# Ordering of the down-projection weight split against the tensor engine's matmuls in the final FFN phase

A Trainium2 kernel in raw Bass, reviewed for correctness before it was run.

## The reference

~~~python
import numpy as np
import jax
import jax.numpy as jnp
def _softmax(x, axis=-1):
    return jax.nn.softmax(x, axis=axis)
def _gelu(x):
    return jax.nn.gelu(x, approximate=True)
def _silu(x):
    return jax.nn.silu(x)
def _sigmoid(x):
    return jax.nn.sigmoid(x)
def _layernorm(x, axis=-1, eps=1e-05):
    m = jnp.mean(x, axis=axis, keepdims=True)
    v = jnp.var(x, axis=axis, keepdims=True)
    return (x - m) / jnp.sqrt(v + eps)
def _scatter_add(tgt, idx, src, axis=0):
    return tgt.at[idx].add(src)
def _segment_sum(src, seg, n):
    return jax.ops.segment_sum(src, seg, n)
kernel_name = 'mk_xattn_ffn_d2_seqx_r8_440429'
def setup_inputs(seed: int=0):
    np.random.seed(seed)
    _w = jnp.asarray
    def _rec_inputs():
        import jax
        import jax.numpy as jnp
        _rk = jax.random.key(seed)
        x = -0.000125 + 0.9999 * jax.random.normal(jax.random.fold_in(_rk, 1), (32, 64, 512), jnp.float32)
        _lenS = 64 - jax.random.randint(jax.random.fold_in(_rk, 7), (32,), 0, max(1, 64 // 4) + 1, jnp.int32)
        _lenS2 = 64 - jax.random.randint(jax.random.fold_in(_rk, 8), (32,), 0, max(1, 64 // 4) + 1, jnp.int32)
        _ctx_4096P = jax.random.normal(jax.random.fold_in(_rk, 11), (32, 16, 512), jnp.float32)
        _ctx_4096c = jax.random.dirichlet(jax.random.fold_in(_rk, 511), 0.3 * jnp.ones((16,), jnp.float32), (32, 64))
        _ctx_4096t = jnp.einsum('bsk,bkd->bsd', _ctx_4096c, _ctx_4096P)
        _ctx_4096t = _ctx_4096t * jax.lax.rsqrt(jnp.mean(jnp.square(_ctx_4096t)) + 1e-12) * 0.953939
        ctx_4096 = -1.52775e-05 + 0.999936 * (_ctx_4096t + 0.3 * jax.random.normal(jax.random.fold_in(_rk, 611), (32, 64, 512), jnp.float32))
        return (x, ctx_4096)
    x, ctx_4096 = _rec_inputs()
    def _L0_xattn_setup():
        import jax, jax.numpy as jnp
        import numpy as np
        NUM_HEADS = 8
        def _proj(W, b, x):
            return jnp.einsum('oi,bil->bol', W, x) + b[:, None]
        key = jax.random.key(seed)
        ks = jax.random.split(key, 11)
        B, D, L = (16, 64, 512)
        s = 1.0 / np.sqrt(D).astype(np.float32)
        return {'x_query': jax.random.normal(ks[0], (B, D, L), jnp.float32), 'x_key': jax.random.normal(ks[1], (B, D, L), jnp.float32), 'x_value': jax.random.normal(ks[2], (B, D, L), jnp.float32), 'Wq': jax.random.normal(ks[3], (D, D), jnp.float32) * s, 'bq': jax.random.normal(ks[4], (D,), jnp.float32) * 0.01, 'Wk': jax.random.normal(ks[5], (D, D), jnp.float32) * s, 'bk': jax.random.normal(ks[6], (D,), jnp.float32) * 0.01, 'Wv': jax.random.normal(ks[7], (D, D), jnp.float32) * s, 'bv': jax.random.normal(ks[8], (D,), jnp.float32) * 0.01, 'Wo': jax.random.normal(ks[9], (D, D), jnp.float32) * s, 'bo': jax.random.normal(ks[10], (D,), jnp.float32) * 0.01}
    _L0_xattn_all = _L0_xattn_setup()
    _L0_xattn_in = {k: v for k, v in _L0_xattn_all.items() if k in ('Wq', 'bq', 'Wk', 'bk', 'Wv', 'bv', 'Wo', 'bo')}
    del _L0_xattn_all
    def _L0_ffn_setup():
        import jax, jax.numpy as jnp
        import numpy as np
        TOP_K = 2
        key = jax.random.key(seed)
        k0, k1, k2 = jax.random.split(key, 3)
        B, S, D, H, E = (4, 256, 512, 512, 8)
        sc = 1.0 / np.sqrt(D).astype(np.float32)
        x = jax.random.normal(k0, (B, S, D), dtype=jnp.float32)
        W_gate = jax.random.normal(k1, (D, E), dtype=jnp.float32) * sc
        b_gate = jnp.zeros((E,), dtype=jnp.float32)
        W_e = jax.random.normal(k2, (E, D, H), dtype=jnp.float32) * sc
        b_e = jnp.zeros((E, H), dtype=jnp.float32)
        return {'x': x, 'W_gate': W_gate, 'b_gate': b_gate, 'W_e': W_e, 'b_e': b_e}
    _L0_ffn_all = _L0_ffn_setup()
    _L0_ffn_in = {k: v for k, v in _L0_ffn_all.items() if k in ('W_gate', 'b_gate', 'W_e', 'b_e')}
    del _L0_ffn_all
    def _L1_xattn_setup():
        import jax, jax.numpy as jnp
        import numpy as np
        EMBED = 512
        HEADS = 32
        GROUP = 4
        KV_HEADS = HEADS // GROUP
        HEAD_DIM = EMBED // HEADS
        B, S = (2, 256)
        key = jax.random.key(seed)
        ks = jax.random.split(key, 7)
        scale = 0.02
        return {'queries': jax.random.normal(ks[0], (B, S, EMBED), dtype=jnp.float32), 'keys': jax.random.normal(ks[1], (B, S, EMBED), dtype=jnp.float32), 'values': jax.random.normal(ks[2], (B, S, EMBED), dtype=jnp.float32), 'Wq': jax.random.normal(ks[3], (EMBED, EMBED), dtype=jnp.float32) * scale, 'Wk': jax.random.normal(ks[4], (EMBED, KV_HEADS * HEAD_DIM), dtype=jnp.float32) * scale, 'Wv': jax.random.normal(ks[5], (EMBED, KV_HEADS * HEAD_DIM), dtype=jnp.float32) * scale, 'Wo': jax.random.normal(ks[6], (EMBED, EMBED), dtype=jnp.float32) * scale}
    _L1_xattn_all = _L1_xattn_setup()
    _L1_xattn_in = {k: v for k, v in _L1_xattn_all.items() if k in ('Wq', 'Wk', 'Wv', 'Wo')}
    del _L1_xattn_all
    def _L1_ffn_setup():
        import jax, jax.numpy as jnp
        import numpy as np
        HIDDEN = 512
        INTER = 1376
        BATCH, SEQ = (2, 256)
        key = jax.random.key(seed)
        ks = jax.random.split(key, 7)
        s_h = 1.0 / np.sqrt(HIDDEN)
        s_i = 1.0 / np.sqrt(INTER)
        return {'hidden_states': jax.random.normal(ks[0], (BATCH, SEQ, HIDDEN), dtype=jnp.float32), 'w_gate': jax.random.uniform(ks[1], (INTER, HIDDEN), jnp.float32, -s_h, s_h), 'b_gate': jax.random.uniform(ks[2], (INTER,), jnp.float32, -s_h, s_h), 'w_up': jax.random.uniform(ks[3], (INTER, HIDDEN), jnp.float32, -s_h, s_h), 'b_up': jax.random.uniform(ks[4], (INTER,), jnp.float32, -s_h, s_h), 'w_down': jax.random.uniform(ks[5], (HIDDEN, INTER), jnp.float32, -s_i, s_i), 'b_down': jax.random.uniform(ks[6], (HIDDEN,), jnp.float32, -s_i, s_i)}
    _L1_ffn_all = _L1_ffn_setup()
    _L1_ffn_in = {k: v for k, v in _L1_ffn_all.items() if k in ('w_gate', 'b_gate', 'w_up', 'b_up', 'w_down', 'b_down')}
    del _L1_ffn_all
    return {'x': x, 'ctx_4096': ctx_4096, 'L0_xattn_Wq': _L0_xattn_in['Wq'], 'L0_xattn_bq': _L0_xattn_in['bq'], 'L0_xattn_Wk': _L0_xattn_in['Wk'], 'L0_xattn_bk': _L0_xattn_in['bk'], 'L0_xattn_Wv': _L0_xattn_in['Wv'], 'L0_xattn_bv': _L0_xattn_in['bv'], 'L0_xattn_Wo': _L0_xattn_in['Wo'], 'L0_xattn_bo': _L0_xattn_in['bo'], 'L0_ffn_W_gate': _L0_ffn_in['W_gate'], 'L0_ffn_b_gate': _L0_ffn_in['b_gate'], 'L0_ffn_W_e': _L0_ffn_in['W_e'], 'L0_ffn_b_e': _L0_ffn_in['b_e'], 'L1_xattn_Wq': _L1_xattn_in['Wq'], 'L1_xattn_Wk': _L1_xattn_in['Wk'], 'L1_xattn_Wv': _L1_xattn_in['Wv'], 'L1_xattn_Wo': _L1_xattn_in['Wo'], 'L1_ffn_w_gate': _L1_ffn_in['w_gate'], 'L1_ffn_b_gate': _L1_ffn_in['b_gate'], 'L1_ffn_w_up': _L1_ffn_in['w_up'], 'L1_ffn_b_up': _L1_ffn_in['b_up'], 'L1_ffn_w_down': _L1_ffn_in['w_down'], 'L1_ffn_b_down': _L1_ffn_in['b_down']}
def reference(x, ctx_4096, L0_xattn_Wq, L0_xattn_bq, L0_xattn_Wk, L0_xattn_bk, L0_xattn_Wv, L0_xattn_bv, L0_xattn_Wo, L0_xattn_bo, L0_ffn_W_gate, L0_ffn_b_gate, L0_ffn_W_e, L0_ffn_b_e, L1_xattn_Wq, L1_xattn_Wk, L1_xattn_Wv, L1_xattn_Wo, L1_ffn_w_gate, L1_ffn_b_gate, L1_ffn_w_up, L1_ffn_b_up, L1_ffn_w_down, L1_ffn_b_down):
    import jax
    import jax.numpy as jnp
    def _L0_xattn_ref(x_query, x_key, x_value, Wq, bq, Wk, bk, Wv, bv, Wo, bo):
        import jax, jax.numpy as jnp
        import numpy as np
        NUM_HEADS = 8
        def _proj(W, b, x):
            return jnp.einsum('oi,bil->bol', W, x) + b[:, None]
        B, D, L = x_query.shape
        h = NUM_HEADS
        Lh = L // h
        q = _proj(Wq, bq, x_query)
        k = _proj(Wk, bk, x_key)
        v = _proj(Wv, bv, x_value)
        qh = q.reshape(B, D, h, Lh).transpose(2, 0, 1, 3)
        kh = k.reshape(B, D, h, Lh).transpose(2, 0, 1, 3)
        vh = v.reshape(B, D, h, Lh).transpose(2, 0, 1, 3)
        scale = 1.0 / jnp.sqrt(jnp.asarray(Lh, x_query.dtype))
        scores = jnp.einsum('hbdk,hbek->hbde', qh, kh) * scale
        p = jax.nn.softmax(scores, axis=-1)
        xh = jnp.einsum('hbde,hbek->hbdk', p, vh)
        x = xh.transpose(1, 2, 0, 3).reshape(B, D, L)
        return _proj(Wo, bo, x)
    def _L0_ffn_ref(x, W_gate, b_gate, W_e, b_e):
        import jax, jax.numpy as jnp
        import numpy as np
        TOP_K = 2
        logits = x @ W_gate + b_gate
        _, top_idx = jax.lax.top_k(logits, TOP_K)
        y_all = jax.nn.relu(jnp.einsum('bsd,edh->bseh', x, W_e) + b_e)
        y = jnp.take_along_axis(y_all, top_idx[..., None], axis=2)
        return y.mean(axis=2)
    def _L1_xattn_ref(queries, keys, values, Wq, Wk, Wv, Wo):
        import jax, jax.numpy as jnp
        import numpy as np
        EMBED = 512
        HEADS = 32
        GROUP = 4
        KV_HEADS = HEADS // GROUP
        HEAD_DIM = EMBED // HEADS
        B, S = (2, 256)
        b, s, _ = queries.shape
        q = (queries @ Wq).reshape(b, s, KV_HEADS, GROUP, HEAD_DIM)
        k = (keys @ Wk).reshape(b, s, KV_HEADS, HEAD_DIM)
        v = (values @ Wv).reshape(b, s, KV_HEADS, HEAD_DIM)
        scale = 1.0 / jnp.sqrt(jnp.asarray(HEAD_DIM, dtype=q.dtype))
        scores = jnp.einsum('bqhgd,bkhd->bhgqk', q, k) * scale
        attn = jax.nn.softmax(scores, axis=-1)
        out = jnp.einsum('bhgqk,bkhd->bqhgd', attn, v)
        out = out.reshape(b, s, EMBED)
        return out @ Wo
    def _L1_ffn_ref(hidden_states, w_gate, b_gate, w_up, b_up, w_down, b_down):
        import jax, jax.numpy as jnp
        import numpy as np
        HIDDEN = 512
        INTER = 1376
        BATCH, SEQ = (2, 256)
        gate = jax.nn.silu(jnp.einsum('bsh,ih->bsi', hidden_states, w_gate) + b_gate)
        up = jnp.einsum('bsh,ih->bsi', hidden_states, w_up) + b_up
        return jnp.einsum('bsi,hi->bsh', gate * up, w_down) + b_down
    x = x + _L0_xattn_ref(_layernorm(x, axis=-1), ctx_4096, ctx_4096, L0_xattn_Wq, L0_xattn_bq, L0_xattn_Wk, L0_xattn_bk, L0_xattn_Wv, L0_xattn_bv, L0_xattn_Wo, L0_xattn_bo)
    x = x + _L0_ffn_ref(_layernorm(x, axis=-1), L0_ffn_W_gate, L0_ffn_b_gate, L0_ffn_W_e, L0_ffn_b_e)
    x = x + _L1_xattn_ref(_layernorm(x, axis=-1), ctx_4096, ctx_4096, L1_xattn_Wq, L1_xattn_Wk, L1_xattn_Wv, L1_xattn_Wo)
    x = x + _L1_ffn_ref(_layernorm(x, axis=-1), L1_ffn_w_gate, L1_ffn_b_gate, L1_ffn_w_up, L1_ffn_b_up, L1_ffn_w_down, L1_ffn_b_down)
    return x
_drawn_inputs = setup_inputs
def setup_inputs(seed=0):
    import zlib
    import numpy as np
    out = dict(_drawn_inputs(seed))
    spreads = {'L0_ffn_b_gate': (0.0, 0.1), 'L0_ffn_b_e': (0.0, 0.1)}
    factors = {'L0_xattn_bq': 4.033,
     'L0_xattn_bk': 2.949,
     'L0_xattn_bv': 4.588,
     'L0_xattn_bo': 6.045,
     'L1_xattn_Wq': 8.0,
     'L1_xattn_Wk': 8.0,
     'L1_ffn_b_gate': 8.0,
     'L1_ffn_b_up': 8.0,
     'L1_ffn_b_down': 4.284}
    for name, (base, spread) in spreads.items():
        noise = np.random.default_rng([zlib.crc32(name.encode()), seed]).standard_normal(out[name].shape)
        drawn = base * np.exp(spread * noise) if base else spread * noise
        out[name] = jnp.asarray(drawn.astype(out[name].dtype))
    for name, factor in factors.items():
        out[name] = (out[name] * factor).astype(out[name].dtype)
    return out
~~~

## The kernel before

This version failed with a data race:

~~~text
RaceCondition: Single-core race (core 0)
READ(d_down_lo) without proper synchronization with prior op WRITE(d_down_lo) which is Pool instruction #404, but this READ is only synchronized with Pool instructions through #403.
Prior Instruction I-6388 :  PL TensorTensor wait:S[d_down_hi_made]>=11 out=[dt.float32r@d_down_lo_set+5120:[[5632, 96], [1, 512]]] in=[dt.float32@d_stage_set:[[1024, 96], [1, 512]], dt.float32@d_down_hi_set+5120:[[5632, 96], [1, 512]]] op=AluOpType.subtract  update:S[d_down_lo_made]++1
Current Instruction I-7214 :  PE Matmult out=[dt.float32@d_pdown0_set:[[512, 128], [1, 512]]] in=[dt.float32r@d_down_lo_set+5120:[[5632, 96], [1, 512]], dt.float32r@d_hid_hi_set:[[1024, 96], [1, 128]]] start_tensor_calc=False stop_tensor_calc=False tile_size=(128, 128) tile_position=(0, 0) 
~~~

Parts that the change does not touch are left out, as marked.

~~~python
import concourse.bass as bass
from concourse import mybir
from contextlib import ExitStack
F32 = mybir.dt.float32
F32R = mybir.dt.float32r
BF16 = mybir.dt.bfloat16
I32 = mybir.dt.int32
U32 = mybir.dt.uint32
ALU = mybir.AluOpType
ACT = mybir.ActivationFunctionType
AX = mybir.AxisListType
P = 128
BATCH, SEQ, DIM = 32, 64, 512
TILES = BATCH * SEQ // P
KD = DIM // P
EPS = 1e-5
H0 = 8
LH = DIM // H0
SCALE0 = LH ** -0.5
EXPERTS = 8
EW = KD * DIM
REGION = BATCH * SEQ + P
BLOCKS = 2 * TILES + EXPERTS - 1
KVH, GROUP, HD = 8, 4, 16
SCALE1 = HD ** -0.5
INTER = 1376
NI = -(-INTER // P)
TG = 4
# ... lines 29 to 56 left out
class Ctx:
# ... lines 58 to 60 left out
    def sb(self, name, shape, dt=F32):
        return self.stack.enter_context(self.nc.sbuf_tensor(self.prefix + name, shape, dt))
    def pb(self, name):
        return self.stack.enter_context(self.nc.psum_tensor(self.prefix + name, [P, 512], F32))
    def sem(self, name):
        self.sems.append(self.stack.enter_context(self.nc.semaphore(self.prefix + name)))
# ... lines 67 to 79 left out
def layer0_phase(nc, shared, a):
    with ExitStack() as stack:
# ... lines 82 to 116 left out
        po = stack.enter_context(nc.psum_tensor("a_po", [P, 2, 512], F32))
        N_CONST = 13
# ... lines 119 to 316 left out
        def _(dve):
# ... lines 318 to 383 left out
            CHOOSE_STEPS, PLACE_STEPS = 10, 5
# ... lines 385 to 498 left out
GUC = 2 * KD * INTER // TILES
def layer1_phase(nc, shared, a):
    with ExitStack() as stack:
# ... lines 502 to 530 left out
        N_CONST = 6
# ... lines 532 to 741 left out
                dve.tensor_tensor(x_in[:, p, :], x_in[:, p, :], y_in[:, p, 1, :], ALU.add).then_inc(x2_ready, 1)
                after(dve, (x2_ready, t + 1), tick=dve_tick)
                dve.bn_stats(stats[:, p, :], x_in[:, p, :]).then_inc(stat_step, 1)
                after(dve, (stat_step, t + 1), tick=dve_tick)
                dve.bn_aggr(mv[:, p, :], stats[:, p, :]).then_inc(mv_ready, 1)
            def keep_low_x(t, p):
                after(dve, (xhi_kept, t + 1), (q_made, t - 1), tick=dve_tick)
                dve.tensor_tensor(xT_lo[:, p, :], pg[:, :], xT_hi[:, p, :].bitcast(F32), ALU.subtract).then_inc(xlo_kept, 1)
            def keep_values(t, p):
                after(dve, (kt_kept, t + 1), (o_made, 4 * t - 4), tick=dve_tick)
                for r in range(2):
                    for b in range(2):
                        made = pg[64 * b:64 * b + 64, P:2 * P].rearrange("p (j r d) -> p j r d", j=4, r=2)
                        dve.tensor_copy(values[64 * r:64 * r + 64, p, b, :, r, 0:HD], made[:, :, r, :]).then_inc(v_kept, 1)
            def shift_scores(i):
                def stage_(t, p):
                    n = 4 * t + i
                    after(dve, (s_made, n + 1), tick=dve_tick)
                    rows = ps[i % 2][:, :].rearrange("p (h e) -> p h e", h=KVH)
                    dve.tensor_reduce(smax[:, i % 2, :], rows, AX.X, ALU.max).then_inc(max_step, 1)
                    after(dve, (max_step, n + 1), (pt_made, n - 1), tick=dve_tick)
                    peak = smax[:, i % 2, :].rearrange("p (h x) -> p h x", x=1).to_broadcast([P, KVH, 64])
                    dve.tensor_tensor(score[:, i % 2, :].rearrange("p (h e) -> p h e", h=KVH), rows, peak, ALU.subtract).then_inc(s_shifted, 1)
                return stage_
            def keep_attn(b):
                def stage_(t, p):
                    n = 2 * t + b
                    after(dve, (o_made, 4 * t + 2 * b + 2), tick=dve_tick)
                    heads = po[b][:, 0:272].rearrange("p (c h d) -> p c h d", c=2, h=KVH)
                    dve.reciprocal(rsum[:, b, :, :, :], heads[:, :, :, HD:HD + 1]).then_inc(sum_step, 1)
                    after(dve, (sum_step, n + 1), (at_made, t - 1), tick=dve_tick)
                    dve.tensor_tensor(attn[:, p, 256 * b:256 * b + 256].rearrange("p (c h d) -> p c h d", c=2, h=KVH), heads[:, :, :, 0:HD],
                                      rsum[:, b, :, :, :].to_broadcast([P, 2, KVH, HD]), ALU.mult).then_inc(o_kept, 1)
                return stage_
            def keep_low_attn(t, p):
                after(dve, (ahi_kept, t + 1), (w_made, t - 1), tick=dve_tick)
                order = "p (g b q) -> p b g q"
                dve.tensor_tensor(aT_lo[:, p, :].rearrange(order, g=GROUP, b=2), pg[:, :].rearrange("p (b g q) -> p b g q", b=2, g=GROUP),
                                  aT_hi[:, p, :].bitcast(F32).rearrange(order, g=GROUP, b=2), ALU.subtract).then_inc(alo_kept, 1)
            def add_attn(t, p):
                after(dve, (w_made, t + 1), (x2_loaded[p], slot_full(t, p)), tick=dve_tick)
                dve.tensor_tensor(x_out[:, p, :], ph[:, :], x_out[:, p, :], ALU.add).then_inc(x3_ready, 1)
                after(dve, (x3_ready, t + 1), (rs3_ready, t - 1), tick=dve_tick)
                dve.bn_stats(stats3[:, p, :], x_out[:, p, :]).then_inc(stat3_step, 1)
                after(dve, (stat3_step, t + 1), tick=dve_tick)
                dve.bn_aggr(mv3[:, p, :], stats3[:, p, :]).then_inc(mv3_ready, 1)
            pipelined(dve, TILES, [(shift_scores(0), 3), (shift_scores(1), 3), (keep_low_attn, 4), (shift_scores(2), 3), (add_second, 1),
                                   (shift_scores(3), 3), (add_attn, 4), (keep_values, 2), (keep_attn(0), 3), (keep_low_x, 2), (keep_attn(1), 3)])
def ffn_phase(nc, shared, a, out):
    TOK, GROUPS, LAST = TG * P, TILES // TG, NI - 1
    with ExitStack() as stack:
        c = Ctx(nc, stack, "d_")
        sb, pb, sem = c.sb, c.pb, c.sem
        down_hi, down_lo = sb("down_hi", [P, NI, DIM], F32R), sb("down_lo", [P, NI, DIM], F32R)
        ident = sb("ident", [P, P])
        b_gate, b_up, minus_gate, b_down = sb("b_gate", [P, NI]), sb("b_up", [P, NI]), sb("minus_gate", [P, NI]), sb("b_down", [P, DIM])
        stage, n_in, x_res = sb("stage", [P, 2, DIM]), sb("n_in", [P, TG, DIM]), sb("x_res", [P, TG, DIM])
        nT_hi, nT_lo = sb("nT_hi", [P, KD, TOK], F32R), sb("nT_lo", [P, KD, TOK], F32R)
        expo, hid = sb("expo", [P, 2, TOK]), sb("hid", [P, 2, TOK])
        hid_hi, hid_lo = sb("hid_hi", [P, 2, TOK], F32R), sb("hid_lo", [P, 2, TOK], F32R)
        pgate, pup = [pb(f"pgate{i}") for i in range(2)], [pb(f"pup{i}") for i in range(2)]
        pdown = [pb(f"pdown{i}") for i in range(TG)]
        tbank = (pgate[1], pup[1])
        names = ("zeroed ident_made bias_loaded minus_made down_hi_made down_lo_made t_made nhi_kept nlo_kept gate_made up_made "
                 "expo_made expo_step gated hid_made hi_made lo_made down_done res_biased y_ready")
        (zeroed, ident_made, bias_loaded, minus_made, down_hi_made, down_lo_made, t_made, nhi_kept, nlo_kept, gate_made, up_made,
         expo_made, expo_step, gated, hid_made, hi_made, lo_made, down_done, res_biased, y_ready) = (sem(n) for n in names.split())
        n_loaded, res_loaded, stored = ([sem(f"{n}{i}") for i in range(TG)] for n in ("n_loaded", "res_loaded", "stored"))
        down_loaded = [sem(f"down_loaded{i}") for i in range(2)]
        sp_tick, act_tick, pool_tick, pe_tick, dve_tick = (sem(e + "_tick") for e in ("sp", "act", "pool", "pe", "dve"))
        stack.callback(c.clear)
        block = stack.enter_context(nc.Block())
        out_v = out.rearrange("(t b) s d -> t (b s) d", b=2)
        gu_hi, gu_lo = shared["gu_hi"], shared["gu_lo"]
        def width(i):
            return min(P, INTER - P * i)
        def read_before(g, i):
            return NI * g + i - (1 if i else 0)
        @block.sync
        def _(sp):
            def load(g):
                for n in range(TG):
                    after(sp, (t_made, TG * (g - 1) + n + 1), tick=sp_tick)
                    sp.dma_start(n_in[:, n, :], shared["n3"][TG * g + n, :, :]).then_inc(n_loaded[n], 16)
            def load_residual(g):
                for n in range(TG):
                    after(sp, (stored[n], 16 * g), tick=sp_tick)
                    sp.dma_start(x_res[:, n, :], shared["x3"][TG * g + n, :, :]).then_inc(res_loaded[n], 16)
            load(0)
            for buf, b in ((b_gate, "b_gate"), (b_up, "b_up")):
                sp.dma_start(buf[:, 0:LAST], a[b + "_main"]).then_inc(bias_loaded, 16)
                sp.dma_start(buf[0:width(LAST), LAST:NI], a[b + "_rest"]).then_inc(bias_loaded, 16)
            sp.dma_start(b_down[:, :], a["b_down"].partition_broadcast(P)).then_inc(bias_loaded, 16)
            for i in range(NI):
                if i >= 2:
                    sp.wait_ge(down_lo_made, i - 1)
                sp.dma_start(stage[0:width(i), i % 2, :], a["w_down"][P * i:P * i + width(i), :]).then_inc(down_loaded[i % 2], 16)
            load_residual(0)
            with sp.Fori(1, GROUPS) as g:
                load(g)
                load_residual(g)
        @block.gpsimd
        def _(pool):
            identity(pool, ident, zeroed, ident_made)
            pool.wait_ge(bias_loaded, 80)
            pool.tensor_scalar(minus_gate[:, 0:LAST], b_gate[:, 0:LAST], -1.0, None, ALU.mult).then_inc(minus_made, 1)
            pool.wait_ge(minus_made, 1)
            pool.tensor_scalar(minus_gate[0:width(LAST), LAST:NI], b_gate[0:width(LAST), LAST:NI], -1.0, None, ALU.mult).then_inc(minus_made, 1)
            for i in range(NI):
                pool.wait_ge(down_hi_made, i + 1)
                w = width(i)
                pool.tensor_tensor(down_lo[0:w, i, :], stage[0:w, i % 2, :], down_hi[0:w, i, :].bitcast(F32), ALU.subtract).then_inc(down_lo_made, 1)
            def group(g):
                for n in range(TG):
                    after(pool, (res_loaded[n], 16 * g + 16), tick=pool_tick)
                    pool.tensor_tensor(x_res[:, n, :], x_res[:, n, :], b_down[:, :], ALU.add).then_inc(res_biased, 1)
                for n in range(TG):
                    after(pool, (y_ready, TG * g + n + 1), tick=pool_tick)
                    pool.dma_start(out_v[TG * g + n, :, :], x_res[:, n, :]).then_inc(stored[n], 16)
            pool.wait_ge(minus_made, 2)
            with pool.Fori(0, GROUPS) as g:
                group(g)
            for n in range(TG):
                pool.wait_ge(stored[n], 16 * GROUPS)
        @block.scalar
        def _(act):
            act.wait_ge(minus_made, 2)
            def keep_high_n(g, n):
                after(act, (t_made, TG * g + n + 1), tick=act_tick)
                act.activation(nT_hi[:, :, P * n:P * n + P], tbank[n % 2][:, :].rearrange("p (k n) -> p k n", k=KD), ACT.Copy).then_inc(nhi_kept, 1)
            def exponent(g, i):
                w = width(i)
                after(act, (gate_made, NI * g + i + 1), (gated, read_before(g, i)), tick=act_tick)
                act.activation(expo[0:w, i % 2, :], pgate[i % 2][0:w, :], ACT.Exp, scale=-1.0, bias=minus_gate[0:w, i:i + 1]).then_inc(expo_made, 1)
            def keep_high(g, i):
                w = width(i)
                after(act, (hid_made, NI * g + i + 1), (down_done, read_before(g, i)), tick=act_tick)
                act.activation(hid_hi[0:w, i % 2, :], hid[0:w, i % 2, :], ACT.Copy).then_inc(hi_made, 1)
            def group(g):
                keep_high_n(g, 0)
                keep_high_n(g, 1)
                if not isinstance(g, int):
                    keep_high(g - 1, LAST)
                keep_high_n(g, 2)
                keep_high_n(g, 3)
                for i in range(NI):
                    if isinstance(g, int):
                        w = width(i)
                        act.wait_ge(down_loaded[i % 2], 16 * (i // 2 + 1))
                        act.activation(down_hi[0:w, i, :], stage[0:w, i % 2, :], ACT.Copy).then_inc(down_hi_made, 1)
                    exponent(g, i)
                    if i:
                        keep_high(g, i - 1)
            group(0)
            with act.Fori(1, GROUPS) as g:
                group(g)
            keep_high(GROUPS - 1, LAST)
        @block.tensor
        def _(pe):
            pe.wait_ge(ident_made, 1)
            def transpose_n(g, n):
                free = (nlo_kept, TG * g + n - 1) if n >= 2 else ((gated, hid_made)[n], NI * g - 1)
                after(pe, (n_loaded[n], 16 * g + 16), free, tick=pe_tick)
                for k in range(KD):
                    mm = pe.transpose(tbank[n % 2][:, P * k:P * k + P], n_in[:, n, P * k:P * k + P], ident[:, :])
                mm.then_inc(t_made, 1)
            def product(g, i, which, bank, read, made):
                w = width(i)
                after(pe, (read, read_before(g, i)), tick=pe_tick)
                for k in range(KD):
                    cols = slice((which * KD + k) * INTER + P * i, (which * KD + k) * INTER + P * i + w)
                    pe.matmul(bank[0:w, :], gu_hi[:, cols], nT_hi[:, k, :], start=k == 0, stop=False)
                    pe.matmul(bank[0:w, :], gu_hi[:, cols], nT_lo[:, k, :], start=False, stop=False)
                    mm = pe.matmul(bank[0:w, :], gu_lo[:, cols], nT_hi[:, k, :], start=False, stop=k == KD - 1)
                mm.then_inc(made, 1)
            def down(g, i):
                w = width(i)
                after(pe, (hi_made, NI * g + i + 1), (lo_made, NI * g + i + 1), tick=pe_tick)
                if isinstance(g, int) and g == 0:
                    pe.wait_ge(down_lo_made, i + 1)
                for n in range(TG):
                    if i == 0:
                        after(pe, (y_ready, TG * (g - 1) + n + 1), tick=pe_tick)
                    hi, lo = hid_hi[0:w, i % 2, P * n:P * n + P], hid_lo[0:w, i % 2, P * n:P * n + P]
                    pe.matmul(pdown[n][:, :], hi, down_hi[0:w, i, :], start=i == 0, stop=False)
                    pe.matmul(pdown[n][:, :], hi, down_lo[0:w, i, :], start=False, stop=False)
                    mm = pe.matmul(pdown[n][:, :], lo, down_hi[0:w, i, :], start=False, stop=i == LAST)
                mm.then_inc(down_done, 1)
            def group(g):
                for n in range(TG):
                    transpose_n(g, n)
                if not isinstance(g, int):
                    down(g - 1, LAST)
                after(pe, (nlo_kept, TG * g + TG), tick=pe_tick)
                for i in range(NI):
                    product(g, i, 0, pgate[i % 2], gated, gate_made)
                    product(g, i, 1, pup[i % 2], hid_made, up_made)
                    if i:
                        down(g, i - 1)
            group(0)
            with pe.Fori(1, GROUPS) as g:
                group(g)
            down(GROUPS - 1, LAST)
        @block.vector
        def _(dve):
            dve.wait_ge(minus_made, 2)
            def keep_low_n(g, n):
                after(dve, (nhi_kept, TG * g + n + 1), tick=dve_tick)
                cols = slice(P * n, P * n + P)
                dve.tensor_tensor(nT_lo[:, :, cols], tbank[n % 2][:, :].rearrange("p (k n) -> p k n", k=KD), nT_hi[:, :, cols].bitcast(F32),
                                  ALU.subtract).then_inc(nlo_kept, 1)
            def activate(g, i):
                w, n = width(i), NI * g + i
                e, h = expo[0:w, i % 2, :], hid[0:w, i % 2, :]
                after(dve, (expo_made, n + 1), tick=dve_tick)
                dve.tensor_scalar(e, e, 1.0, None, ALU.add).then_inc(expo_step, 1)
                after(dve, (expo_step, 2 * n + 1), tick=dve_tick)
                dve.reciprocal(e, e).then_inc(expo_step, 1)
                after(dve, (expo_step, 2 * n + 2), (hi_made, read_before(g, i)), (lo_made, read_before(g, i)), tick=dve_tick)
                dve.scalar_tensor_tensor(h, pgate[i % 2][0:w, :], b_gate[0:w, i:i + 1], e, ALU.add, ALU.mult).then_inc(gated, 1)
                after(dve, (gated, n + 1), (up_made, n + 1), tick=dve_tick)
                dve.scalar_tensor_tensor(h, pup[i % 2][0:w, :], b_up[0:w, i:i + 1], h, ALU.add, ALU.mult).then_inc(hid_made, 1)
            def keep_low(g, i):
                w = width(i)
                after(dve, (hi_made, NI * g + i + 1), (down_done, read_before(g, i)), tick=dve_tick)
                dve.tensor_tensor(hid_lo[0:w, i % 2, :], hid[0:w, i % 2, :], hid_hi[0:w, i % 2, :].bitcast(F32), ALU.subtract).then_inc(lo_made, 1)
            def finish(g):
                after(dve, (down_done, NI * g + NI), tick=dve_tick)
                for n in range(TG):
                    after(dve, (res_biased, TG * g + n + 1), tick=dve_tick)
                    dve.tensor_tensor(x_res[:, n, :], pdown[n][:, :], x_res[:, n, :], ALU.add).then_inc(y_ready, 1)
            def group(g):
                keep_low_n(g, 0)
                keep_low_n(g, 1)
                if not isinstance(g, int):
                    keep_low(g - 1, LAST)
                keep_low_n(g, 2)
                keep_low_n(g, 3)
                if not isinstance(g, int):
                    finish(g - 1)
                for i in range(NI):
                    activate(g, i)
                    keep_low(g, i) if i < LAST else None
            group(0)
            with dve.Fori(1, GROUPS) as g:
                group(g)
            keep_low(GROUPS - 1, LAST)
            finish(GROUPS - 1)
def build(nc, a, out, phases=4):
    with ExitStack() as stack:
        def sb(name, shape, dt=F32):
            return stack.enter_context(nc.sbuf_tensor(name, shape, dt))
        def dram(name, shape):
            return nc.dram_tensor(name, shape, F32, kind="Internal").ap()
        shared = {
            "xs": dram("expert_rows", [EXPERTS * REGION, DIM]), "ys": dram("expert_results", [BLOCKS * P, DIM]),
            "x1": dram("x_after_attention0", [TILES, P, DIM]), "x3": dram("x_after_attention1", [TILES, P, DIM]),
            "n3": dram("norm_after_attention1", [TILES, P, DIM]),
            "last": sb("last", [P, 1]), "table": sb("table", [P, 2, BLOCKS], I32), "y_at": sb("y_at", [P, 2 * TILES], I32),
        }
        shared["x2"] = dram("x_after_experts", [TILES, P, DIM])
        with ExitStack() as moe:
            shared["w_hi"] = moe.enter_context(nc.sbuf_tensor("expert_w_hi", [P, EXPERTS * EW], F32R))
            shared["w_lo"] = moe.enter_context(nc.sbuf_tensor("expert_w_lo", [P, EXPERTS * EW], F32R))
            layer0_phase(nc, shared, {k: a[v] for k, v in dict(
                x="x", ctx="ctx_4096", Wq="L0_xattn_Wq", bq="L0_xattn_bq", Wk="L0_xattn_Wk", bk="L0_xattn_bk",
                Wv="L0_xattn_Wv", bv="L0_xattn_bv", Wo="L0_xattn_Wo", bo="L0_xattn_bo",
                W_gate="L0_ffn_W_gate", b_gate="L0_ffn_b_gate", W_e="L0_ffn_W_e").items()})
            if phases < 2:
                return
            expert_phase(nc, shared, a["L0_ffn_b_e"])
        if phases < 3:
            return
        shared["gu_hi"] = sb("gate_up_hi", [P, 2 * KD * INTER], F32R)
        shared["gu_lo"] = sb("gate_up_lo", [P, 2 * KD * INTER], F32R)
        layer1_phase(nc, shared, {"ctxT": a["ctxT"], "gate_up": a["gate_up"], "Wq": a["L1_xattn_Wq"], "Wk": a["L1_xattn_Wk"],
                                  "Wv": a["L1_xattn_Wv"], "Wo": a["L1_xattn_Wo"]})
        if phases < 4:
            return
        ffn_phase(nc, shared, {"w_down": a["L1_ffn_w_down"], "b_down": a["L1_ffn_b_down"],
                               **{k: a[k] for k in ("b_gate_main", "b_gate_rest", "b_up_main", "b_up_rest")}}, out)
TRANSPOSED = ("L0_xattn_Wq", "L0_xattn_Wk", "L0_xattn_Wv", "L0_xattn_Wo", "L1_ffn_w_gate", "L1_ffn_w_up", "L1_ffn_w_down")
def layout(inputs):
    import numpy as np
    a = {n: np.asarray(x) for n, x in inputs.items()}
    a = {n: x.T if n in TRANSPOSED else x for n, x in a.items()}
    a["ctxT"] = a["ctx_4096"].reshape(TILES, P, KD, P).transpose(0, 3, 2, 1).reshape(TILES, P, DIM)
    a["L1_xattn_Wq"] = a["L1_xattn_Wq"].reshape(DIM, KVH, GROUP, HD).transpose(0, 2, 1, 3).reshape(DIM, DIM)
    a["L1_xattn_Wo"] = a["L1_xattn_Wo"].reshape(KVH, GROUP, HD, DIM).transpose(1, 0, 2, 3).reshape(DIM, DIM)
    both = np.stack([a.pop("L1_ffn_w_gate"), a.pop("L1_ffn_w_up")])
    a["gate_up"] = both.reshape(2, KD, P, 2, INTER // 2).transpose(0, 1, 3, 2, 4).reshape(TILES, P, INTER // 2)
    for b in ("gate", "up"):
        bias, full = a.pop("L1_ffn_b_" + b), INTER // P
        a[f"b_{b}_main"] = bias[:full * P].reshape(full, P).T
        a[f"b_{b}_rest"] = bias[full * P:].reshape(-1, 1)
    return {n: np.ascontiguousarray(x) for n, x in a.items()}
def kernel(**inputs):
    import numpy as np
    from concourse import bacc
    from concourse.bass_utils import run_bass_kernel_spmd
    nc = bacc.Bacc("TRN2", target_bir_lowering=False, num_devices=1)
    arrays = layout(inputs)
    args = {n: nc.dram_tensor(n, x.shape, mybir.dt.from_np(x.dtype), kind="ExternalInput").ap() for n, x in arrays.items()}
    out = nc.dram_tensor("out", (BATCH, SEQ, DIM), F32, kind="ExternalOutput").ap()
    build(nc, args, out)
    result = run_bass_kernel_spmd(nc, [arrays], core_ids=[0])
    return result.results[0]["out"]
~~~

## The change

The FFN phase loads `w_down` block by block during group 0, splits each block into `down_hi` (scalar engine) and `down_lo` (Pool), and multiplies from the two parts. The last block of each group but the final one is multiplied one group later, inside the runtime loop. The change makes the tensor engine wait, once, for all `NI` low parts after group 0 and before it enters the loop. Every later `down` call can then read the resident weights with no further wait.

~~~diff
--- before.py
+++ after.py
@@ -938,8 +938,9 @@
                     product(g, i, 1, pup[i % 2], hid_made, up_made)
                     if i:
                         down(g, i - 1)
             group(0)
+            pe.wait_ge(down_lo_made, NI)
             with pe.Fori(1, GROUPS) as g:
                 group(g)
             down(GROUPS - 1, LAST)
         @block.vector
~~~

## The check

The check is the build for the chip, then a run in the instruction-level simulator with its race detector on. The run must end, and the outputs must be finite and agree with the reference within bounds. The ways it can end:

A. it passes
B. a data race: two accesses to the same memory (SBUF, PSUM or DRAM) that nothing orders, a PSUM bank conflict among them
C. a semaphore race: a wait that different increments can meet, or an increment or clear that is not ordered with a wait and can change what the wait sees
D. deadlock or hang: instructions wait on each other for ever, whether the build finds the cycle, the simulator stops, or the run times out
E. NaN or inf turns up in an output or on the way
F. wrong values: finite, but they differ from the reference by more than the check allows
G. a read of memory that was never written or still holds another tile's data, or an access out of bounds
H. the build refuses the kernel: no space, an operand or instruction that the hardware rules do not allow, or a check of the builder such as low-precision accumulation
I. the chip stops the program with an error

## The review, before the run

**The reported race.** `NI` is 11 and `LAST` is 10. Offset 5120 in `d_down_lo` is block 10. In group 0 the tensor engine runs `down(0, 0)` to `down(0, 9)`, each behind `pe.wait_ge(down_lo_made, i + 1)`, so it has seen at most 10. Block 10 of group 0 is multiplied by `down(g - 1, LAST)` at g = 1. There g is a register, so the `isinstance` guard skips the wait. `pe.wait_ge(down_lo_made, NI)` supplies the eleventh increment ahead of the loop and covers all later reads, including the final `down(GROUPS - 1, LAST)`. Pool waits for `down_hi_made` before each subtract, so `down_hi` block 10 is covered too.

**Can the new wait hang?** This is the place to distrust.
- The eleventh increment needs Act to copy `down_hi` block 10. Act does that before `exponent(0, 10)` and after `keep_high(0, 8)`.
- `keep_high(0, 8)` needs `hid_made` 9 and `down_done` 7. The tensor engine has issued that work before it reaches the wait.
- SP loads stage block 10 once `down_lo_made` reaches 9.
- Pool enters its group loop only after all eleven subtracts, so no residual or store wait stands ahead of them.
- Nothing in the chain needs a group 1 transpose, so there is no cycle.

**Group 1 and later, which the earlier run barely reached.**
- `n_in`: reload waits on `t_made` for the same slot in the previous group. Safe.
- Transposes borrow `pgate[1]` and `pup[1]`. Their last use is block 9, and `NI * g - 1` on `gated`/`hid_made` covers it. Block 10 sits in bank 0 of each pair. For n = 2, 3 the wait is `nlo_kept`. Safe.
- `nT_hi`/`nT_lo` overwrite: `t_made` comes from transposes issued after the previous group's products. TensorE matmuls complete in program order (Trainium skill, "TensorE: Matmul & The Clock Gate"). Safe.
- `product(g, 0)`: `read_before` gives `NI * g`, so block 10 of both banks has been read. For i = 1 the `nlo_kept` wait at `TG * g + TG` covers the borrowed banks.
- `hid`, `hid_hi`, `hid_lo`, `expo`: slot 0 passes from block 10 to block 0 with count `NI * g`. Slot 1 passes from 9 to 1 with the same count. Block 10 needs `NI * (g - 1) + 9`, meaning block 8 is finished. Correct.
- `pdown[n]`: the restart at i = 0 waits for `y_ready` of the same n in the previous group. There are four banks, one per n, eight in all with the gate and up banks.
- `x_res`: load, `res_loaded`, Pool bias add, `res_biased`, vector add, `y_ready`, store, `stored`, next load. This is a closed chain with one DMA semaphore per slot for the load and one for the store.

**Progress across groups.** The vector engine reaches `finish(0)` after `keep_low_n(1, 3)`, and `load(1)` precedes `load_residual(1)` on SP. `load(2)` waits behind the stores of group 0, which need only group 1 transposes. No cycle.

**Counts.** `bias_loaded` reaches 5 × 16 = 80. `expo_step` gets two per block and is waited at 2n+1 and 2n+2. Each `stored[n]` ends at 64, and Pool waits for it.

**Layout and numerics.** The last block is 96 wide on every operand. The `gate_up` column order matches `(which * KD + k) * INTER`. SiLU is (g+b)/(1+exp(-g-b)) with `minus_gate` as the bias. The three-term hi/lo product keeps near-fp32 accuracy. The expert routing and the two attention phases are mostly hidden, so a value mismatch there cannot be excluded. The body of `after` is hidden as well.

**Build.** The only addition is an immediate wait before a loop, the pattern Pool already uses with `pool.wait_ge(minus_made, 2)`.

Chances: A 82%, B 5%, C 2%, D 2%, E 1%, F 6%, G 1%, H 1%, I 0%.

Forecast: A

## The result

The version passed the check.

## Why

**The repaired place.** `NI` is 11 and `LAST` is 10. The report's `d_down_lo_set+5120` is block 10, since each block is 512 columns. Pool writes it with the subtract that carries `S[d_down_hi_made]>=11`, the last of its eleven.

In the earlier version the tensor engine waited on `down_lo_made` only inside `if isinstance(g, int) and g == 0:`. During `group(0)` it calls `down` for blocks 0 to 9, so its highest wait there is 10. Block 10 is read only by `down(g - 1, LAST)` in the loop and by `down(GROUPS - 1, LAST)` after it, and both skip the guard. The tool's "only synchronized with Pool instructions through #403" fits that count.

No other wait carried the missing order to the first such read, `down(0, LAST)` in the loop's first trip. Later reads of block 10 follow the `y_ready` waits of `down(1, 0)`, which lead back through `finish(0)` and `res_biased` to Pool after its eleven subtracts. `hi_made` and `lo_made` concern `hid`, and come from the scalar and vector engines. SP waits for at most `i - 1` = 9. Now `pe.wait_ge(down_lo_made, NI)` stands before the loop in the tensor engine's own stream. Nothing writes `down_lo` afterwards, so one wait covers every later read.

**Why the wait ends.** Block 10's subtract needs the scalar engine's copy of block 10. In code order that copy follows `exponent(0, 9)` and `keep_high(0, 8)`. These need `gate_made` 10, `hid_made` 9 and `down_done` 7, all fed by tensor work issued in `group(0)`, ahead of the wait. SP loads block 10 once `down_lo_made` is 9. Pool reaches its residual loop only after all eleven subtracts.

**Slips that would break it (not run).**
- `NI - 1` adds nothing, because `down(0, 9)` already waits for 10. The earlier run shows the race at that level.
- `NI + 1` never ends, since Pool gives eleven increments.
- Before `group(0)`, the wait would precede the tensor engine's first transpose. On the scalar engine, `keep_high_n(0, 0)`, which waits for `t_made`, precedes the first `down_hi` copy. The tensor engine would wait for Pool, Pool for the scalar engine, and the scalar engine for that transpose: a deadlock.
- After the loop, the first trip's read of block 10 would race again.

**Group crossings.** The banks `pgate[1]` and `pup[1]` serve as transpose targets. Their last user in a group is block 9, and `((gated, hid_made)[n], NI * g - 1)` waits for it. The same order also follows from the preceding `down(g - 1, 9)`, whose `hi_made` and `lo_made` waits need `hid_made` of block 9, so a count one lower here would not by itself expose the bank. `pdown[n]` restarts behind `(y_ready, TG * (g - 1) + n + 1)`, the add that drained the same bank. `x_res` is reloaded only after `(stored[n], 16 * g)`, with one semaphore per slot.

**What the runs settle.** The two versions differ by one line; one raced on `d_down_lo`, the other passed. That ties the race to this missing wait and shows that no further fault stops the check. The operands in the earlier report fit the loop body and the last call alike, but by the code the unordered read is the one in the loop's first trip, since the last call comes after the `y_ready` waits of group 0. The pass does not tell how far the outputs lie inside the bounds. The body of `after` and most of the other three phases are not printed, so their soundness rests on the pass alone.

## On a chip

No run on a chip is shown. The FFN's SiLU goes through `ACT.Exp`, which the Trainium skill ("ScalarE: Activation LUTs") measures on trn2 at up to 165 ULP off for inputs in [1,2); nothing shown says how near the simulator's values are to that, or how much margin the bounds leave. That the new order holds on silicon rests on the code: Pool's subtract itself carries `.then_inc(down_lo_made, 1)`, and the tensor engine waits for the full count of 11.

## The review in hindsight

The review was right. The deciding step was to turn offset 5120 into block 10 and count the waits: "so it has seen at most 10", then "the eleventh increment ahead of the loop". It went on to ask what the eleventh increment itself needs, and found that nothing in that chain stands behind the new wait. That closed the risk of a hang, which an added wait brings.

It also counted the reuse of banks and slots across groups, which the earlier report could not vouch for.

One sentence is looser than the code. The review says that the stores of group 0 "need only group 1 transposes". They follow `finish(0)`, which waits for `down_done` 11, so they also need `down(0, LAST)` and the `keep_high` and `keep_low` of block 10 before it. All of these come before the group 1 blocks in their engines' order, so the conclusion stands.

## What to carry to other kernels

When a loop is software-pipelined so that its last block is handled one trip later, check that waits guarded by the first trip also cover that block; here the guard reached 10 of 11 increments. When adding a wait, trace back everything the awaited increment needs, and confirm that the waiting engine issues its share of it earlier in its own stream. Where data is written once and read inside a runtime loop, check that the reading engine is ordered, directly or through another engine's waits, after the final write before its first read of the last part (here by a wait for the final count, which the writing instructions themselves raise), and that nothing rewrites the data later.
